# A change to a kernel

A Trainium2 kernel in raw Bass. Each change is traced through the code before it is run; then its result is given, and at the end why.

## The inputs

From the reference program:

~~~python
kernel_name = 'mk_cond_resid_d2_seqx_r2_552d44'
~~~

The reference program's inputs, by name, type and shape:

~~~text
x: float32 [4, 1024, 512]
itok_B_0_15: int32 [4]
itok_B_0_2: int32 [4]
L0_cond_fc1_w: float32 [2048, 512]
L0_cond_fc1_b: float32 [2048]
L0_cond_fc2_w: float32 [384, 2048]
L0_cond_fc2_b: float32 [384]
L0_cond_experts_w: float32 [16, 128, 2048]
L0_cond_experts_b: float32 [16, 128]
L1_cond_W1: float32 [512, 128]
L1_cond_b1: float32 [128]
L1_cond_v: float32 [128]
~~~

## The kernel

This version passes the check below. Parts that the changes do not touch are left out, as marked.

~~~python
import concourse.bass as bass
from concourse import mybir
from contextlib import ExitStack
NB, SEQ, D = 4, 1024, 512
HID, SHARED, PART = 2048, 384, 128
A = 128
P = 128
TT = 512
HC, DC, OC = HID // P, D // P, D // P
CH = SEQ // P
# ... lines 11 to 54 stand in the diff
        rows.append(x1_tasks(s))
    if t == 0 and kind == "loop":
        rows.append(pool_tasks(s))
# ... lines 58 to 98 stand in the diff
    with ctx:
        def sb(name, shape, dt=f32):
            return ctx.enter_context(nc.sbuf_tensor(name, shape, dt))
        def pb(name):
            return ctx.enter_context(nc.psum_tensor(name, [P, 512], f32))
        def sem(name):
            return ctx.enter_context(nc.semaphore(name))
        w1T = sb("w1T", [P, HC, D])
        w2T = sb("w2T", [P, HC, D])
        w1h, w1l = sb("w1h", [P, 2, D], f32r), sb("w1l", [P, 2, D], f32r)
        w2h, w2l = sb("w2h", [P, 2, D], f32r), sb("w2l", [P, 2, D], f32r)
# ... lines 110 to 116 stand in the diff
        W1h, W1l = sb("W1h", [P, DC, A], f32r), sb("W1l", [P, DC, A], f32r)
        Ph, Pl = sb("Ph", [P, CH, P], f32r), sb("Pl", [P, CH, P], f32r)
        Ws = sb("Ws", [P, CH, P], f32r)
        E4 = sb("E4", [P, CH, P], f32r)
# ... lines 121 to 123 left out
        ident = sb("ident", [P, P])
        ones2 = sb("ones2", [P, 2], f32r)
        ones8 = sb("ones8", [CH, P])
        rep = sb("rep", [CH, GROUPS, 32])
        K0, KS, KP, KC = (sb(n, [P, MW]) for n in ("K0", "KS", "KP", "KC"))
        kt = sb("kt", [P, MW])
        TM = sb("TM", [P, MW])
# ... lines 131 to 137 stand in the diff
        F8, G8 = sb("F8", [CH, P + 1]), sb("G8", [CH, P + 1])
        DG = sb("DG", [CH, CH])
        st = sb("st", [P, 2 * CH + 1])
        t88, m0 = sb("t88", [CH, CH]), sb("m0", [CH, P])
# ... lines 142 to 167 stand in the diff
        passed = sem("passed")
# ... lines 169 to 175 stand in the diff
                eng.wait_ge(s, value)
        def wait_used(eng, kind, b, pos):
            eng.wait_ge(bank_read[bank_of(kind, pos)], bank_turn(kind, b, pos) + 1)
        def gate(eng, s, value):
            wait(eng, s, value)
            eng.sem_inc(passed, 1)
# ... lines 182 to 186 left out
        def slot_no(b, t, s):
            return b * 2 * HC + (t * HC + s)
        def tile_before(b, t):
            return b * 2 + (t - 1)
        def batch_of(ap, b):
            return ap[bass.ds(b, 1)]
# ... lines 193 to 248 stand in the diff
            def link(ins):
                steps[0] += 1
                ins.then_inc(gstep, 1)
                pool.wait_ge(gstep, steps[0])
# ... lines 253 to 255 left out
                    out=ap, in_=ap, compare_op=ALU.not_equal if equal else ALU.is_ge, fill=fill,
                    base=k * base, pattern=[[k * coef, count]], channel_multiplier=k * cm)
# ... lines 258 to 268 stand in the diff
            link(nc.gpsimd.memset(E4[:, :, :].bitcast(f32), 0.0))
            link(nc.gpsimd.memset(F8[:, :], NEG))
            link(nc.gpsimd.memset(G8[:, :], NEG))
            for tile in (K0, KS, KP):
                link(nc.gpsimd.memset(tile[:, :], 0.0))
            link(nc.gpsimd.memset(KC[:, :], 0.0))
            for gr in range(GROUPS):
# ... lines 276 to 279 left out
            for gr in range(GROUPS):
                rows = slice(32 * gr, 32 * gr + 32)
# ... lines 282 to 298 left out
            def part(kind, b):
# ... lines 300 to 313 left out
                then(nc.gpsimd.tensor_scalar(kt[:, :], KS[:, :], tyf[:, 2:3], None, ALU.mult))
                then(nc.gpsimd.tensor_scalar(TM[:, :], KP[:, :], tyf[:, 1:2], None, ALU.mult))
                then(nc.gpsimd.tensor_tensor(TM[:, :], TM[:, :], kt[:, :], ALU.add))
# ... lines 317 to 324 stand in the diff
                            nc.gpsimd.tensor_tensor(oo[:, c % OUTS, :], oo[:, c % OUTS, :], xnl[:, c, :].bitcast(f32),
                                                    ALU.add).then_inc(row_sum, 1)
            run(pool, part)
        @block.tensor
        def _(pe):
            def three(ps, ah, al, bh, bl, first, last):
                nc.tensor.matmul(ps, ah, bh, start=first, stop=False)
                nc.tensor.matmul(ps, ah, bl, start=False, stop=False)
# ... lines 333 to 345 stand in the diff
                last.then_inc(fc1_done, 1)
            def fc2(b, t, s):
                ring, S = s % 2, slot_no(b, t, s)
                pe.wait_ge(w2lo, S + 1)
                pe.wait_ge(hlo, S + 1)
                for oc in range(OC):
                    if s == 0:
                        wait(pe, ysum, tile_before(b, t) * OC + (oc + 1))
# ... lines 354 to 371 stand in the diff
                        last = nc.tensor.transpose(bank[:, i * P:(i + 1) * P], x1T[:, i, c * P:(c + 1) * P], ident[:, :])
                elif task[0] == "attn":
                    if kind == "first":
                        pe.wait_ge(W1lo, 1)
                    for dc in range(DC):
                        pe.wait_ge(x1lo, T1 * OC + (dc + 1))
                        last = three(bank[:, :], W1h[:, dc, :], W1l[:, dc, :], xh[1 - t][:, dc, :], xl[1 - t][:, dc, :],
                                     dc == 0, dc == DC - 1)
                elif task[0] == "score":
                    wait_used(pe, kind, b, at(kind, t, ("attn",)))
                    if kind == "first":
                        pe.wait_ge(vz_done, 1)
                    for i in range(CT):
                        last = nc.tensor.matmul(bank[0:CH, 0:P], vz[:, (1 - t) * CT + i, :], th[:, i * P:(i + 1) * P],
                                                start=(i == 0), stop=(i == CT - 1))
                elif task[0] == "stats":
# ... lines 388 to 390 left out
                    last = nc.tensor.matmul(bank[:, 2 * CH:2 * CH + 1], rep[:, :, :].rearrange("c g k -> c (g k)"),
                                            F8[:, P:P + 1], start=True, stop=True)
                elif task[0] == "bc":
                    pe.wait_ge(chain, b * NCHAIN)
                    for i in range(CT):
                        c = task[1] * CT + i
                        last = nc.tensor.matmul(bank[:, i * P:(i + 1) * P], ident[0:CH, c:c + 1].to_broadcast([CH, P]),
                                                m8[:, :], start=True, stop=True)
                elif task[0] == "sums":
                    pe.wait_ge(Elo, b)
                    wait_used(pe, kind, b, at(kind, t, ("xn", CT - 1)))
                    for c in range(CH):
# ... lines 403 to 415 stand in the diff
                        last = nc.tensor.matmul(two, Ws[:, c, :], B1s[:, :], start=False, stop=True)
                elif task[0] == "pool":
                    c = task[1]
                    three(bank[:, :], Ph[:, c, :], Pl[:, c, :], xnh[:, c, :], xnl[:, c, :], True, False)
                    last = nc.tensor.matmul(bank[:, :], Ws[:, c, :], Bs[:, :], start=False, stop=True)
                last.then_inc(job_done, 1)
            def part(kind, b):
# ... lines 423 to 444 stand in the diff
            def hi(out_, in_):
# ... lines 446 to 471 stand in the diff
                    hi(xh[1 - t][:, oc, :], x1T[:, oc, :]).then_inc(x1hi, 1)
                elif task[0] == "xn":
                    if task[1] == 0 and t == 1 and kind == "loop":
                        wait_used(act, kind, b, at(kind, 0, ("pool", CH - 1)))
                    hi(xnh[:, (1 - t) * CT + task[1], :], bank[:, :]).then_inc(xnhi, 1)
                elif task[0] == "attn":
                    nc.scalar.activation(th[:, :], bank[:, :], ACT.Tanh, bias=bcol[:, R_B1:R_B1 + 1]
                                         ).then_inc(bank_read[bank_of(kind, pos)], 1)
                elif task[0] == "expE":
# ... lines 481 to 492 stand in the diff
                    hi(B1s[:, :], bank[:, 0:2]).then_inc(sumhi, 1)
            def part(kind, b):
                for t, s, early, late in BODIES[kind]:
                    if kind != "tail":
                        S, ring = slot_no(b, t, s), s % 2
                        split_w1(kind, b, t, s)
# ... lines 499 to 522 stand in the diff
            def lo(out_, in_, hi_):
                return nc.vector.tensor_tensor(out_, in_, hi_.bitcast(f32), ALU.subtract)
            def task_part(kind, b, t, task, pos):
# ... lines 526 to 551 stand in the diff
                elif task[0] == "x1":
                    oc = task[1]
                    dve.wait_ge(ysum, T1 * OC + (oc + 1))
                    nc.vector.tensor_tensor(x1T[:, oc, :], x1T[:, oc, :], xl[1 - t][:, oc, :].bitcast(f32),
                                            ALU.add).then_inc(x1_done, 1)
                elif task[0] == "x1lo":
                    oc = task[1]
                    dve.wait_ge(x1hi, T1 * OC + (oc + 1))
                    lo(xl[1 - t][:, oc, :], x1T[:, oc, :], xh[1 - t][:, oc, :]).then_inc(x1lo, 1)
                elif task[0] == "xn":
                    c = (1 - t) * CT + task[1]
                    dve.wait_ge(xnhi, T1 * CT + (task[1] + 1))
                    if task[1] == 0 and t == 1 and kind == "loop":
                        dve.wait_ge(row_sum, b * CH)
# ... lines 566 to 573 left out
                elif task[0] == "stats":
                    nc.vector.tensor_copy(st[:, :], bank[:, 0:2 * CH + 1]).then_inc(used, 1)
# ... lines 576 to 578 left out
                elif task[0] == "bc":
# ... lines 580 to 583 left out
                    half = slice(task[1] * TT, (task[1] + 1) * TT)
                    cross = TM[:, P + task[1] * CT:P + (task[1] + 1) * CT]
                    nc.vector.scalar_tensor_tensor(
                        Wf[:, half].rearrange("p (c n) -> p c n", c=CT), bank[:, :].rearrange("p (c n) -> p c n", c=CT),
                        st[:, 2 * CH:2 * CH + 1], cross.unsqueeze(2).to_broadcast([P, CT, P]), ALU.add, ALU.add
# ... lines 589 to 608 stand in the diff
                elif task[0] == "sums1":
# ... lines 610 to 625 stand in the diff
                ins.then_inc(chain, 1)
                dve.wait_ge(chain, b * NCHAIN + (number - NCHAIN))
            def maxima(b):
# ... lines 629 to 631 left out
                nc.vector.tensor_scalar(DG[:, :], ident[0:CH, 0:CH], F8[:, P:P + 1], None, ALU.mult).then_inc(chain, 1)
            def row_maxima(b):
                nc.vector.tensor_tensor(Ef[:, :], st[:, 0:CH], st[:, CH:2 * CH], ALU.subtract).then_inc(chain, 1)
# ... lines 635 to 637 left out
                link(nc.vector.scalar_tensor_tensor(m0[:, :], G8[:, 1:P + 1], TM[0:CH, NP_:NP_ + 1], m0[:, :],
                                                    ALU.add, ALU.max), b, 8)
                link(nc.vector.scalar_tensor_tensor(m0[:, :], F8[:, 0:P], TM[0:CH, NS:NS + 1], m0[:, :],
                                                    ALU.add, ALU.max), b, 9)
# ... lines 642 to 650 stand in the diff
                        nc.vector.tensor_copy(diagonal[:, ::CH + 1], bcol[:, R_V:R_V + 1].to_broadcast([P, CH])
                                              ).then_inc(vz_done, 1)
                    if kind != "tail":
                        S, ring = slot_no(b, t, s), s % 2
                        nxt = (s + 1) % HC
                        dve.wait_ge(w1hi, S + 2)
# ... lines 657 to 689 stand in the diff
    build(nc, *args)
    r = run_bass_kernel_spmd(nc, [arrays], core_ids=[0])
    return r.results[0]["out_x"]
~~~

## The check

Each version is built for the chip and then run in the instruction-level simulator with its race detector on. The run must end, and the outputs must be finite and agree with the reference within bounds. A version can fail by a data race, a semaphore race, a deadlock, NaN or inf, wrong values, a read of memory that it has not written, or a refusal by the build. The simulator fills memory that was never written with NaN and refuses most reads of bytes that still belong to an earlier tile.

## Change 1, to the kernel above

~~~diff
--- before.py
+++ after.py
@@ -11,44 +11,30 @@
 CT = TT // P
 NEG = -1.0e30
 GROUPS = 4
-RAW = 4
 OUTS = 4
+BC = CH // 2
 TRI = slice(0, P)
 CROSS = slice(P, P + CH)
 SEEN = slice(P + CH, P + 2 * CH)
 CNT = slice(P + 2 * CH, P + 3 * CH)
 NS, NP_, NC = P + 3 * CH, P + 3 * CH + 1, P + 3 * CH + 2
 MW = P + 3 * CH + 4
-R_FC1, R_FC2, R_EXP, R_B1, R_V = 0, HC, HC + SHARED // P, HC + SHARED // P + NB, HC + SHARED // P + NB + 1
-NBR = R_V + 1
-BANK = {"x", "w1", "w2", "xn", "attn", "score", "stats", "bc", "sums", "sums1", "den", "pool"}
-LOADED = {"x", "w1", "w2"}
-PROLOGUE = [("x", 0, 0, 0), ("x", 0, 0, 1), ("w1", 0), ("x", 0, 0, 2), ("x", 0, 0, 3), ("w1", 1)]
+R_FC1, R_FC2, R_B1, R_V, R_EXP = 0, HC, HC + SHARED // P, HC + SHARED // P + 1, HC + SHARED // P + 2
+NFIX, NBR = R_EXP, R_EXP + NB
+W1_LOADS = [(0, 1), (1, 2), (2, 4), (4, 8), (8, 12), (12, 16)]
+BANK = {"xn", "attn", "score", "stats", "bc", "sums", "sums1", "den", "pool"}
 def each(kind):
     return [(kind, oc) for oc in range(OC)]
 def x1_tasks(s):
     return {0: ([], each("ysum")), 1: ([], each("x1")), 2: (each("x1lo"), [("xn", 0)]), 3: ([("xn", 1)], [("attn",)]),
             4: ([("xn", 2)], [("xn", 3)]), 5: ([("score",)], [])}.get(s, ([], []))
 def pool_tasks(s):
-    return {6: ([("stats",)], []), 8: ([("bc", 0)], [("bc", 1)]), 9: ([], [("expE",), ("expPW",)]),
-            10: ([("sums",)], [("sums1",)]), 11: ([("den",)], []), 12: ([("pool", 0)], [("pool", 1)]),
-            13: ([("pool", 2)], [("pool", 3)]), 14: ([("pool", 4)], [("pool", 5)]),
+    return {6: ([("stats",)], []), 8: ([("bc", 0)], [("bc", 1)]), 9: ([], [("expE",), ("expPW", 0)]),
+            10: ([("sums",), ("expPW", 1)], [("sums1",)]), 11: ([("den", 0, CH)], []),
+            12: ([("pool", 0)], [("pool", 1)]), 13: ([("pool", 2)], [("pool", 3)]), 14: ([("pool", 4)], [("pool", 5)]),
             15: ([("pool", 6)], [("pool", 7)])}.get(s, ([], []))
 def load_tasks(kind, t, s):
-    x_ = lambda c: ("x", t, 1 - t, c)
-    if kind == "first" and t == 0:
-        w1 = [("w1", s + 2)] if s + 2 < HC else []
-        w2 = {0: [(0, 0), (1, 0), (2, 0), (3, 0)], 3: [(2, 1), (3, 1)]}.get(
-            s, [((s - 1) % 4, 1)] if s < 3 else [(s % 4, s // 4 + 1)] if s < 12 else [])
-        w2 = [("w2", ob, q, 0) for ob, q in w2]
-        late = {12: [x_(0)], 13: [x_(1)], 14: [x_(2)], 15: [x_(3)]}.get(s, [])
-        return w1 + w2[:len(w2) // 2], w2[len(w2) // 2:] + late
-    if t == 0:
-        ex = lambda q: ("w2", OC - 1, q, 0)
-        return {2: ([ex(1)], []), 5: ([], [x_(0)]), 6: ([], [x_(1)]), 7: ([ex(2)], [x_(2)]), 9: ([x_(3)], []),
-                11: ([], [ex(3)])}.get(s, ([], []))
-    return {5: ([], [x_(0)]), 6: ([x_(1)], []), 8: ([x_(2)], []), 10: ([x_(3)], []),
-            12: ([("w2", OC - 1, 0, 1)], [])}.get(s, ([], []))
+    return {5: ([], [("x", 0)]), 6: ([], [("x", 1)]), 7: ([("x", 2)], [("x", 3)])}.get(s, ([], []))
 def slot_tasks(kind, t, s):
     rows = [load_tasks(kind, t, s)]
     if t == 1 or kind == "loop":
@@ -58,41 +44,37 @@
     return sum((r[0] for r in rows), []), sum((r[1] for r in rows), [])
 TAIL_ORDER = [("ysum", 0), ("ysum", 1), ("x1", 0), ("ysum", 2), ("x1", 1), ("x1lo", 0), ("ysum", 3), ("x1", 2),
               ("x1lo", 1), ("x1", 3), ("x1lo", 2), ("x1lo", 3), ("attn",), ("xn", 0), ("score",), ("xn", 1), ("stats",),
-              ("expE",), ("xn", 2), ("xn", 3), ("sums",), ("sums1",), ("bc", 0), ("bc", 1), ("expPW",), ("den",)] + \
-             [("pool", c) for c in range(CH)]
+              ("expE",), ("xn", 2), ("xn", 3), ("bc", 0), ("bc", 1), ("sums",), ("sums1",), ("expPW", 0), ("expPW", 1),
+              ("den", 0, BC)] + [("pool", c) for c in range(BC)] + [("den", BC, CH)] + [("pool", c) for c in range(BC, CH)]
 def body(kind):
-    job = load = len(PROLOGUE) if kind == "first" else 0
+    job = 0
     out = []
     for t, s in [(0, 0)] if kind == "tail" else [(t, s) for t in range(2) for s in range(HC)]:
         rows = []
         for part in ([], TAIL_ORDER) if kind == "tail" else slot_tasks(kind, t, s):
             rows.append([])
             for task in part:
-                rows[-1].append((task, job, load))
+                rows[-1].append((task, job))
                 job += task[0] in BANK
-                load += task[0] in LOADED
         out.append((t, s, *rows))
-    return out, job, load
-FIRST, J0, L0 = body("first")
-LOOP, J, L = body("loop")
-TAIL, _, _ = body("tail")
-assert J % 2 == 0 and L % RAW == 0
+    return out, job
+FIRST, J0 = body("first")
+LOOP, J = body("loop")
+TAIL, _ = body("tail")
 BODIES = {"first": FIRST, "loop": LOOP, "tail": TAIL}
+JB, JB_TAIL = 2, 4
+assert J % JB == 0 and (J0 + (NB - 1) * J) % JB == 0
 def job_of(kind, b, pos):
     return pos if kind == "first" else b * J + (J0 - J + pos)
 def bank_of(kind, pos):
-    return pos % 2 if kind == "first" else (J0 + pos) % 2
+    return pos % JB_TAIL if kind == "tail" else (pos if kind == "first" else J0 + pos) % JB
 def bank_turn(kind, b, pos):
-    return pos // 2 if kind == "first" else b * (J // 2) + ((J0 + pos) // 2 - J // 2)
+    if kind == "tail":
+        return pos // JB_TAIL + ((J0 + (NB - 1) * J) // JB if pos % JB_TAIL < JB else 0)
+    return pos // JB if kind == "first" else b * (J // JB) + ((J0 + pos) // JB - J // JB)
 def at(kind, t, task):
-    return next(pos for tt, _, early, late in BODIES[kind] for k, pos, _ in early + late if tt == t and k == task)
-def at_before(t, task):
-    return at("loop", t, task) - J
-def raw_of(kind, pos):
-    return pos % RAW if kind == "first" else (L0 + pos) % RAW
-def raw_turn(kind, b, pos):
-    return pos // RAW if kind == "first" else b * (L // RAW) + ((L0 + pos) // RAW - L // RAW)
-def build(nc, x, tok_e, tok_t, fc1_w, fc1_b, fc2_w, fc2_b, exp_w, exp_b, W1, b1, v, out):
+    return next(pos for tt, _, early, late in BODIES[kind] for k, pos in early + late if tt == t and k == task)
+def build(nc, x, tok_e, tok_t, fc1_w, fc2_w, exp_w, exp_b, W1, biases, out):
     f32, f32r, i32 = mybir.dt.float32, mybir.dt.float32r, mybir.dt.int32
     ALU, ACT, AX = mybir.AluOpType, mybir.ActivationFunctionType, mybir.AxisListType
     ctx = ExitStack()
@@ -110,7 +92,7 @@
         xh = [sb(f"xh{i}", [P, DC, TT], f32r) for i in range(2)]
         xl = [sb(f"xl{i}", [P, DC, TT], f32r) for i in range(2)]
         x1T = sb("x1T", [P, OC, TT])
-        raw = sb("raw", [P, RAW, 512])
+        raw = sb("raw", [P, DC, TT])
         g = sb("g", [P, 2, TT])
         hh, hl = sb("hh", [P, 2, TT], f32r), sb("hl", [P, 2, TT], f32r)
         xnh, xnl = sb("xnh", [P, CH, D], f32r), sb("xnl", [P, CH, D], f32r)
@@ -131,7 +113,6 @@
         ty = sb("ty", [P, 1], i32)
         tyf = sb("tyf", [P, 4])
         cnti = sb("cnti", [P, 2 * CH], i32)
-        brow = sb("brow", [NBR, P])
         bcol = sb("bcol", [P, NBR])
         vz = sb("vz", [P, CH, CH])
         s8a, s8 = sb("s8a", [CH, P]), sb("s8", [CH, P])
@@ -142,26 +123,30 @@
         mc = sb("mc", [CH, 1])
         m8 = sb("m8", [CH, P])
         Ef = sb("Ef", [P, CH])
+        E1 = sb("E1", [P, GROUPS, 32], f32r)
         rd = sb("rd", [P, CH])
         Pf = x1T[:, 0:2, :].rearrange("p a n -> p (a n)")
         oo = x1T
+        xfull, last_rows = w1T[:, 0:CH, :], w1T[:, CH:2 * CH, :]
         Wf = x1T[:, 2:4, :].rearrange("p a n -> p (a n)")
         yb = [pb(f"y{i}") for i in range(OC)]
         hb = [pb(f"h{i}") for i in range(2)]
-        jb = [pb(f"j{i}") for i in range(2)]
-        raw_in = [sem(f"raw_in{i}") for i in range(RAW)]
+        jb = [pb(f"j{i}") for i in range(JB)] + hb
+        raw_in = [sem(f"raw_in{i}") for i in range(DC)]
+        w1_in = [sem(f"w1_in{i}") for i in range(len(W1_LOADS))]
+        w2_in, exp_in = [sem(f"w2_in{q}") for q in range(4)], [sem(f"exp_in{q}") for q in range(4)]
         bias_in, W1_in, type_in = sem("bias_in"), sem("W1_in"), sem("type_in")
         out_put = [sem(f"out_put{i}") for i in range(OUTS)]
         const_done, mask_done = sem("const_done"), sem("mask_done")
         gstep = sem("gstep")
-        bias_turned, bcol_done, vz_done = sem("bias_turned"), sem("bcol_done"), sem("vz_done")
+        vz_done = sem("vz_done")
         job_done = sem("job_done")
-        bank_read = [sem(f"bank_read{i}") for i in range(2)]
+        bank_read = [sem(f"bank_read{i}") for i in range(JB_TAIL)]
         fc1_done, fc2_done = sem("fc1_done"), sem("fc2_done")
         w1hi, w1lo, w2hi, w2lo = sem("w1hi"), sem("w1lo"), sem("w2hi"), sem("w2lo")
         W1hi, W1lo = sem("W1hi"), sem("W1lo")
         gelu_done, hhi, hlo = sem("gelu_done"), sem("hhi"), sem("hlo")
-        xhi, xnhi = sem("xhi"), sem("xnhi")
+        xhi, xlo, xnhi = sem("xhi"), sem("xlo"), sem("xnhi")
         ysum, x1_done, x1hi, x1lo = sem("ysum"), sem("x1_done"), sem("x1hi"), sem("x1lo")
         chain = sem("chain")
         exp_done = sem("exp_done")
@@ -169,7 +154,7 @@
         Ehi, Elo = sem("Ehi"), sem("Elo")
         PWhi, Plo, Wlo = sem("PWhi"), sem("Plo"), sem("Wlo")
         sumhi = sem("sumhi")
-        rd_done, row_sum = sem("rd_done"), sem("row_sum")
+        rd_done, row_sum, xfull_done = sem("rd_done"), sem("row_sum"), sem("xfull_done")
         NCHAIN, DIAG = 10, 3
         def wait(eng, s, value):
             if not (isinstance(value, int) and value <= 0):
@@ -193,56 +178,70 @@
         block = ctx.enter_context(nc.Block())
         @block.sync
         def _(sp):
-            order = {k: [r[0] for _, _, early, late in BODIES[k] for r in early + late if r[0][0] in LOADED] for k in ("first", "loop")}
-            order["first"] = PROLOGUE + order["first"]
-            def source(task, b):
-                if task[0] == "x":
-                    _, ahead, t, c = task
-                    rows = batch_of(x, (b + ahead) % NB)
-                    return rows[:, t * TT + c * P:t * TT + (c + 1) * P, :].rearrange("o p n -> (o p) n")
-                if task[0] == "w1":
-                    return fc1_w[task[1] * P:(task[1] + 1) * P, :]
-                _, ob, q, ahead = task
-                if ob < OC - 1:
-                    return fc2_w[ob * P:(ob + 1) * P, q * 512:(q + 1) * 512]
-                e = sp.value_load(batch_of(tok_e, (b + ahead) % NB).rearrange("(o n) -> o n", o=1),
-                                  min_val=0, max_val=exp_w.shape[0] - 1)
-                return batch_of(exp_w, e)[:, :, q * 512:(q + 1) * 512].rearrange("o p n -> (o p) n")
-            def load(kind, b, n):
-                slot = raw_of(kind, n)
-                sp.dma_start(raw[:, slot, :], source(order[kind][n], b)).then_inc(raw_in[slot], 16)
-            def follow(kind, b, pos, n):
-                gate(sp, job_done, job_of(kind, b, pos) + 1)
-                if n + RAW < len(order[kind]):
-                    load(kind, b, n + RAW)
-                else:
-                    load("loop", b + 1, n + RAW - len(order[kind]))
+            def load_x(kind, b, t, dc):
+                rows = batch_of(x, (b + t) % NB)
+                gate(sp, xlo, (b * 2 + t) * DC + (dc + 1))
+                sp.dma_start(raw[:, dc, :], rows[:, dc * P:(dc + 1) * P, (1 - t) * TT:(2 - t) * TT].rearrange("o p n -> (o p) n")
+                             ).then_inc(raw_in[dc], 16)
+            def load_expert(e, q):
+                sp.dma_start(w2T[:, 4 * q:4 * q + 4, SHARED:OC * P],
+                             batch_of(exp_w, e)[:, :, 4 * q:4 * q + 4, :].rearrange("o p c n -> (o p) c n")
+                             ).then_inc(exp_in[q], 16)
+            def expert_of(b):
+                return sp.value_load(batch_of(tok_e, b).rearrange("(o n) -> o n", o=1), min_val=0, max_val=exp_w.shape[0] - 1)
             def part(kind, b):
                 if kind != "first":
                     gate(sp, mask_done, b - 1)
                     sp.dma_start(ty[:, :], batch_of(tok_t, b - 1).rearrange("(o n) -> o n", o=1).to_broadcast([P, 1])
                                  ).then_inc(type_in, 16)
                 for t, s, early, late in BODIES[kind]:
-                    for task, pos, n in early + late:
-                        if task[0] in LOADED:
-                            follow(kind, b, pos, n)
+                    if s == 0 and kind != "tail":
+                        for dc in range(DC):
+                            load_x(kind, b, t, dc)
+                    for task, pos in early + late:
                         if task[0] == "pool":
                             c = task[1]
-                            gate(sp, row_sum, b * CH + (c + 1 - CH))
-                            sp.dma_start(batch_of(out, b - 1)[:, c * P:(c + 1) * P, :].rearrange("o p n -> (o p) n"),
-                                         oo[:, c % OUTS, :]).then_inc(out_put[c % OUTS], 16)
-            for n in range(RAW):
-                load("first", 0, n)
-            for n in range(len(PROLOGUE)):
-                follow("first", 0, n, n)
-                if n == 1:
-                    sp.dma_start(x1T[:, 0, :].rearrange("p (c a) -> p c a", c=DC),
-                                 W1.rearrange("(c p) a -> p c a", p=P)).then_inc(W1_in, 16)
+                            rows = last_rows[:, c, :] if kind == "tail" else oo[:, c % OUTS, :]
+                            if kind == "tail":
+                                sp.wait_ge(bank_read[bank_of(kind, pos)], bank_turn(kind, b, pos) + 1)
+                            else:
+                                gate(sp, row_sum, b * CH + (c + 1 - CH))
+                            sp.dma_start(batch_of(out, b - 1)[:, c * P:(c + 1) * P, :].rearrange("o p n -> (o p) n"), rows
+                                         ).then_inc(out_put[c % OUTS], 16)
+                    if t == 1 and s == 0:
+                        e = expert_of((b + 1) % NB)
+                    if t == 1 and s % 4 == 3:
+                        gate(sp, w2lo, slot_no(b, t, s) + 1)
+                        load_expert(e, s // 4)
+            def load_w1(n):
+                lo_, hi_ = W1_LOADS[n]
+                sp.dma_start(w1T[:, lo_:hi_, :], fc1_w[:, lo_:hi_, :]).then_inc(w1_in[n], 16)
+            def load_w2(q):
+                sp.dma_start(w2T[:, 4 * q:4 * q + 4, 0:SHARED], fc2_w[:, 4 * q:4 * q + 4, :]).then_inc(w2_in[q], 16)
+            for dc in range(DC):
+                sp.dma_start(raw[:, dc, :], x[0:1, dc * P:(dc + 1) * P, 0:TT].rearrange("o p n -> (o p) n")
+                             ).then_inc(raw_in[dc], 16)
+                if dc == 0:
+                    load_w1(0)
+            load_w1(1)
+            e = expert_of(0)
+            load_w2(0)
+            load_expert(e, 0)
+            load_w1(2)
+            load_w1(3)
+            for q in range(1, 4):
+                load_w2(q)
+                load_expert(e, q)
+                if q < 3:
+                    load_w1(3 + q)
+            sp.dma_start(x1T[:, 0, :], W1).then_inc(W1_in, 16)
             run(sp, part)
             for i in range(OUTS):
                 sp.wait_ge(out_put[i], 16 * NB * CH // OUTS)
-            for i in range(RAW):
-                sp.wait_ge(raw_in[i], 16 * len([n for n in range(L0 + (NB - 1) * L + RAW) if n % RAW == i]))
+            for i in range(DC):
+                sp.wait_ge(raw_in[i], 16 * (2 * NB + 1))
+            for q in range(4):
+                sp.wait_ge(exp_in[q], 16 * (NB + 1))
         @block.gpsimd
         def _(pool):
             steps = [0]
@@ -258,11 +257,10 @@
             link(nc.gpsimd.memset(ident[:, :], 0.0))
             mark(ident[:, :], -1, P, 1, equal=True, fill=1.0).then_inc(const_done, 1)
             pool.wait_ge(const_done, 1)
-            for r, src in ((R_FC1, fc1_b), (R_FC2, fc2_b), (R_B1, b1), (R_V, v)):
-                pool.dma_start(brow[r:r + src.shape[0] // P, :], src.rearrange("(c p) -> c p", p=P)).then_inc(bias_in, 16)
+            pool.dma_start(bcol[:, 0:NFIX], biases).then_inc(bias_in, 16)
             for b in range(NB):
                 e = pool.value_load(tok_e[b:b + 1].rearrange("(o n) -> o n", o=1), min_val=0, max_val=exp_b.shape[0] - 1)
-                pool.dma_start(brow[R_EXP + b:R_EXP + b + 1, :], batch_of(exp_b, e)).then_inc(bias_in, 16)
+                pool.dma_start(bcol[:, R_EXP + b:R_EXP + b + 1], batch_of(exp_b, e).rearrange("o p -> p o")).then_inc(bias_in, 16)
             link(nc.gpsimd.memset(ones8[:, :], 1.0))
             link(nc.gpsimd.memset(ones2[:, :].bitcast(f32), 1.0))
             link(nc.gpsimd.memset(vz[:, :, :], 0.0))
@@ -317,8 +315,14 @@
                 then(nc.gpsimd.tensor_scalar(kt[:, :], KC[:, :], tyf[:, 3:4], None, ALU.mult))
                 then(nc.gpsimd.tensor_tensor(TM[:, :], TM[:, :], kt[:, :], ALU.add))
                 nc.gpsimd.tensor_tensor(TM[:, :], TM[:, :], K0[:, :], ALU.add).then_inc(mask_done, 1)
+                if kind == "tail":
+                    for c in range(CH):
+                        wait_used(pool, kind, b, at(kind, 0, ("xn", c % CT)) if c >= CT else at(kind, 0, ("xn", 0)))
+                        nc.gpsimd.tensor_tensor(xfull[:, c, :], xnh[:, c, :].bitcast(f32), xnl[:, c, :].bitcast(f32),
+                                                ALU.add).then_inc(xfull_done, 1)
+                    return
                 for t, s, early, late in BODIES[kind]:
-                    for task, pos, _ in early + late:
+                    for task, pos in early + late:
                         if task[0] == "pool":
                             c = task[1]
                             wait_used(pool, kind, b, pos)
@@ -333,13 +337,11 @@
                 return nc.tensor.matmul(ps, al, bh, start=False, stop=last)
             def fc1(kind, b, t, s):
                 ring, S = s % 2, slot_no(b, t, s)
-                if s == 0:
-                    last_chunk = (at(kind, 0, ("x", 0, 1, CT - 1)) if t == 1 else
-                                  PROLOGUE.index(("x", 0, 0, CT - 1)) if kind == "first" else at_before(1, ("x", 1, 0, CT - 1)))
-                    wait_used(pe, kind, b, last_chunk)
                 pe.wait_ge(w1lo, S + 1)
                 wait(pe, gelu_done, S - 1)
                 for dc in range(DC):
+                    if s == 0:
+                        pe.wait_ge(xlo, (b * 2 + t) * DC + (dc + 1))
                     w = slice(dc * P, (dc + 1) * P)
                     last = three(hb[ring][:, :], w1h[:, ring, w], w1l[:, ring, w], xh[t][:, dc, :], xl[t][:, dc, :],
                                  dc == 0, dc == DC - 1)
@@ -354,18 +356,13 @@
                     w = slice(oc * P, (oc + 1) * P)
                     three(yb[oc][:, :], w2h[:, ring, w], w2l[:, ring, w], hh[:, ring, :], hl[:, ring, :],
                           s == 0, s == HC - 1).then_inc(fc2_done, 1)
-            def job(kind, b, t, task, pos, n):
+            def job(kind, b, t, task, pos):
                 if task[0] not in BANK:
                     return
                 bank = jb[bank_of(kind, pos)]
                 T1 = tile_before(b, t)
                 wait(pe, bank_read[bank_of(kind, pos)], bank_turn(kind, b, pos))
-                if task[0] in LOADED:
-                    r = raw_of(kind, n)
-                    pe.wait_ge(raw_in[r], raw_turn(kind, b, n) * 16 + 16)
-                    for i in range(4):
-                        last = nc.tensor.transpose(bank[:, i * P:(i + 1) * P], raw[:, r, i * P:(i + 1) * P], ident[:, :])
-                elif task[0] == "xn":
+                if task[0] == "xn":
                     c = task[1]
                     pe.wait_ge(x1_done, T1 * OC + OC)
                     for i in range(OC):
@@ -403,13 +400,14 @@
                         nc.tensor.matmul(bank[:, :], E4[:, c, :], xnh[:, c, :], start=(c == 0), stop=False)
                         last = nc.tensor.matmul(bank[:, :], E4[:, c, :], xnl[:, c, :], start=False, stop=(c == CH - 1))
                 elif task[0] == "sums1":
-                    for c in range(CH):
-                        last = nc.tensor.matmul(bank[:, 0:2], E4[:, c, :], ones2[:, :], start=(c == 0), stop=(c == CH - 1))
+                    last = nc.tensor.matmul(bank[:, 0:2], E1[:, :, :].rearrange("p g c -> p (g c)"), ones2[:, :],
+                                            start=True, stop=True)
                 elif task[0] == "den":
-                    pe.wait_ge(Plo, b)
-                    pe.wait_ge(Wlo, b)
+                    _, c0, c1 = task
+                    pe.wait_ge(Plo, b * 2 + (c1 // BC - 2))
+                    pe.wait_ge(Wlo, b * 2 + (c1 // BC - 2))
                     wait_used(pe, kind, b, at(kind, t, ("sums1",)))
-                    for c in range(CH):
+                    for c in range(c0, c1):
                         two = bank[:, 2 * c:2 * c + 2]
                         nc.tensor.matmul(two, Ph[:, c, :], ones2[:, :], start=True, stop=False)
                         nc.tensor.matmul(two, Pl[:, c, :], ones2[:, :], start=False, stop=False)
@@ -423,22 +421,17 @@
                 for t, s, early, late in BODIES[kind]:
                     if kind != "tail":
                         fc1(kind, b, t, s)
-                    if kind == "first" and t == 0 and s == 0:
-                        pe.wait_ge(bias_in, 16 * (4 + NB))
-                        nc.tensor.transpose(yb[0][:, 0:NBR], brow[:, :], ident[0:NBR, 0:NBR]).then_inc(bias_turned, 1)
-                    for task, pos, n in early:
-                        job(kind, b, t, task, pos, n)
+                    for task, pos in early:
+                        job(kind, b, t, task, pos)
                     if s > 0:
                         fc2(b, t, s - 1)
                     elif t == 1:
                         fc2(b, 0, HC - 1)
                     elif kind != "first":
                         fc2(b - 1, 1, HC - 1)
-                    for task, pos, n in late:
-                        job(kind, b, t, task, pos, n)
+                    for task, pos in late:
+                        job(kind, b, t, task, pos)
             pe.wait_ge(const_done, 1)
-            for n, task in enumerate(PROLOGUE):
-                job("first", 0, 0, task, n, n)
             run(pe, part)
         @block.scalar
         def _(act):
@@ -446,26 +439,27 @@
                 return nc.scalar.activation(out_, in_, ACT.Copy)
             def split_w1(kind, b, t, s):
                 nxt, S1 = (s + 1) % HC, slot_no(b, t, s + 1)
-                if kind == "first" and t == 0 and nxt:
-                    wait_used(act, kind, b, PROLOGUE.index(("w1", nxt)) if nxt < 2 else at(kind, 0, ("w1", nxt)))
+                first_use = [lo_ for lo_, _ in W1_LOADS]
+                if kind == "first" and t == 0 and nxt in first_use:
+                    act.wait_ge(w1_in[first_use.index(nxt)], 16)
                 wait(act, fc1_done, S1 - 1)
                 hi(w1h[:, nxt % 2, :], w1T[:, nxt, :]).then_inc(w1hi, 1)
             def split_w2(kind, b, t, s):
                 if t == 0 and s % 4 == 0:
-                    if kind == "loop" and s == 0:
-                        wait_used(act, kind, b, at_before(1, ("w2", OC - 1, 0, 1)))
-                    else:
-                        wait_used(act, kind, b, at(kind, 0, ("w2", OC - 1, s // 4, 0)))
+                    if kind == "first":
+                        act.wait_ge(w2_in[s // 4], 16)
+                    act.wait_ge(exp_in[s // 4], b * 16 + 16)
                 wait(act, fc2_done, (slot_no(b, t, s) - 2) * OC + OC)
                 hi(w2h[:, s % 2, :], w2T[:, s, :]).then_inc(w2hi, 1)
             def task_part(kind, b, t, task, pos):
                 T1 = tile_before(b, t)
                 bank = jb[bank_of(kind, pos)]
-                if task[0] in ("x", "xn", "attn", "sums", "sums1"):
+                if task[0] in ("xn", "attn", "sums", "sums1"):
                     act.wait_ge(job_done, job_of(kind, b, pos) + 1)
                 if task[0] == "x":
-                    _, _, tt, c = task
-                    hi(xh[tt][:, :, c * P:(c + 1) * P], bank[:, :].rearrange("p (d n) -> p d n", d=DC)).then_inc(xhi, 1)
+                    dc = task[1]
+                    act.wait_ge(raw_in[dc], (b * 2 + t) * 16 + 32)
+                    hi(xh[1 - t][:, dc, :], raw[:, dc, :]).then_inc(xhi, 1)
                 elif task[0] == "x1":
                     oc = task[1]
                     act.wait_ge(x1_done, T1 * OC + (oc + 1))
@@ -481,12 +475,14 @@
                     act.wait_ge(chain, b * NCHAIN + (DIAG + 1 - NCHAIN))
                     nc.scalar.activation(Ef[:, :], Ef[:, :], ACT.Exp).then_inc(exp_done, 1)
                 elif task[0] == "expPW":
-                    wait_used(act, kind, b, at(kind, t, ("bc", 1)))
+                    h = task[1]
+                    wait_used(act, kind, b, at(kind, t, ("bc", h)))
+                    half, cs = slice(h * TT, (h + 1) * TT), slice(h * BC, (h + 1) * BC)
                     for tile in (Pf, Wf):
-                        nc.scalar.activation(tile, tile, ACT.Exp).then_inc(exp_done, 1)
+                        nc.scalar.activation(tile[:, half], tile[:, half], ACT.Exp).then_inc(exp_done, 1)
                     for i, (part_, full) in enumerate(((Ph, Pf), (Ws, Wf))):
-                        act.wait_ge(exp_done, b * 3 - 1 + i)
-                        hi(part_[:, :, :].rearrange("p c n -> p (c n)"), full).then_inc(PWhi, 1)
+                        act.wait_ge(exp_done, b * 5 + (2 * h + i - 3))
+                        hi(part_[:, cs, :].rearrange("p c n -> p (c n)"), full[:, half]).then_inc(PWhi, 1)
                 elif task[0] == "sums":
                     hi(Bs[:, :], bank[:, :]).then_inc(sumhi, 1)
                 elif task[0] == "sums1":
@@ -499,24 +495,24 @@
                         act.wait_ge(fc1_done, S + 1)
                         wait(act, hlo, S - 1)
                         if kind == "first" and t == 0 and s == 0:
-                            act.wait_ge(bcol_done, 1)
+                            act.wait_ge(bias_in, 16 * (1 + NB))
                         nc.scalar.activation(g[:, ring, :], hb[ring][:, :], ACT.Gelu,
                                              bias=bcol[:, R_FC1 + s:R_FC1 + s + 1]).then_inc(gelu_done, 1)
                         wait(act, fc2_done, (S - 2) * OC + OC)
                         act.wait_ge(gelu_done, S + 1)
                         hi(hh[:, ring, :], g[:, ring, :]).then_inc(hhi, 1)
-                        if kind != "first" or t == 1:
-                            split_w2(kind, b, t, s)
-                    for task, pos, _ in early + late:
+                        split_w2(kind, b, t, s)
+                    if kind == "first" and t == 0 and s == HC // 2:
+                        act.wait_ge(W1_in, 16)
+                        hi(W1h[:, :, :].rearrange("p c a -> p (c a)"), x1T[:, 0, :]).then_inc(W1hi, 1)
+                    for task, pos in early + late:
                         task_part(kind, b, t, task, pos)
-                    if kind == "first" and t == 0:
-                        split_w2(kind, b, t, s)
-            for n, task in enumerate(PROLOGUE):
-                task_part("first", 0, 0, task, n)
-            wait_used(act, "first", 0, PROLOGUE.index(("w1", 0)))
-            hi(w1h[:, 0, :], w1T[:, 0, :]).then_inc(w1hi, 1)
-            act.wait_ge(W1_in, 16)
-            hi(W1h[:, :, :].rearrange("p c a -> p (c a)"), x1T[:, 0, :]).then_inc(W1hi, 1)
+            for dc in range(DC):
+                act.wait_ge(raw_in[dc], 16)
+                hi(xh[0][:, dc, :], raw[:, dc, :]).then_inc(xhi, 1)
+                if dc == 0:
+                    act.wait_ge(w1_in[0], 16)
+                    hi(w1h[:, 0, :], w1T[:, 0, :]).then_inc(w1hi, 1)
             run(act, part)
         @block.vector
         def _(dve):
@@ -526,26 +522,20 @@
                 T1 = tile_before(b, t)
                 bk = bank_of(kind, pos)
                 bank, used = jb[bk], bank_read[bk]
-                if task[0] in ("w1", "w2", "score", "stats", "bc", "den", "pool"):
+                if task[0] in ("score", "stats", "bc", "den", "pool"):
                     dve.wait_ge(job_done, job_of(kind, b, pos) + 1)
                 if task[0] == "x":
-                    _, _, tt, c = task
-                    in_prologue = kind == "first" and pos < len(PROLOGUE)
-                    dve.wait_ge(xhi, c + 1 if in_prologue else b * 2 * CT + ((t + 1) * CT + c + 1))
-                    where = (slice(None), slice(None), slice(c * P, (c + 1) * P))
-                    lo(xl[tt][where], bank[:, :].rearrange("p (d n) -> p d n", d=DC), xh[tt][where]).then_inc(used, 1)
-                elif task[0] == "w1":
-                    nc.vector.tensor_copy(w1T[:, task[1], :], bank[:, :]).then_inc(used, 1)
-                elif task[0] == "w2":
-                    _, ob, q, _ = task
-                    nc.vector.tensor_copy(w2T[:, 4 * q:4 * q + 4, ob * P:(ob + 1) * P],
-                                          bank[:, :].rearrange("p (d n) -> p d n", d=4)).then_inc(used, 1)
+                    dc = task[1]
+                    dve.wait_ge(xhi, (b * 2 + t) * DC + (DC + dc + 1))
+                    lo(xl[1 - t][:, dc, :], raw[:, dc, :], xh[1 - t][:, dc, :]).then_inc(xlo, 1)
                 elif task[0] == "ysum":
                     oc = task[1]
                     bias = (bcol[:, R_FC2 + oc:R_FC2 + oc + 1] if oc < OC - 1 else
                             bcol[:, bass.ds(b + (R_EXP + t - 1), 1)])
                     if t == 1 and kind == "loop":
                         dve.wait_ge(out_put[oc], b * (16 * CH // OUTS))
+                    if kind == "first":
+                        dve.wait_ge(W1lo, 1)
                     dve.wait_ge(fc2_done, T1 * HC * OC + ((HC - 1) * OC + oc + 1))
                     nc.vector.scalar_tensor_tensor(x1T[:, oc, :], yb[oc][:, :], bias, xh[1 - t][:, oc, :].bitcast(f32),
                                                    ALU.add, ALU.add).then_inc(ysum, 1)
@@ -589,20 +579,25 @@
                     ).then_inc(used, 1)
                 elif task[0] == "expE":
                     diagonal = E4[:, :, :].rearrange("p c n -> p (c n)")
-                    dve.wait_ge(exp_done, b * 3 - 2)
+                    dve.wait_ge(exp_done, b * 5 - 4)
+                    nc.vector.tensor_copy(E1[:, 0:GROUPS - 1, 0:CH], Ef[:, :].unsqueeze(1).to_broadcast([P, GROUPS - 1, CH]))
                     for gr in range(GROUPS - 1):
                         last = nc.vector.tensor_copy(diagonal[:, 32 * gr:32 * gr + (CH - 1) * (P + 1) + 1:P + 1], Ef[:, :])
                     last.then_inc(Ehi, 1)
                     dve.wait_ge(Ehi, b)
                     gr = GROUPS - 1
+                    lo(E1[:, gr, 0:CH], Ef[:, :], E1[:, 0, 0:CH])
                     lo(diagonal[:, 32 * gr:32 * gr + (CH - 1) * (P + 1) + 1:P + 1], Ef[:, :],
                        diagonal[:, 0:(CH - 1) * (P + 1) + 1:P + 1]).then_inc(Elo, 1)
                 elif task[0] == "expPW":
-                    dve.wait_ge(PWhi, b * 2 - 1)
-                    lo(Pl[:, :, :].rearrange("p c n -> p (c n)"), Pf, Ph[:, :, :].rearrange("p c n -> p (c n)")).then_inc(Plo, 1)
-                    dve.wait_ge(PWhi, b * 2)
-                    third = Ws[64:96, :, :].rearrange("p c n -> p (c n)")
-                    lo(third, Wf[64:96, :], third).then_inc(Wlo, 1)
+                    h = task[1]
+                    half, cs = slice(h * TT, (h + 1) * TT), slice(h * BC, (h + 1) * BC)
+                    dve.wait_ge(PWhi, b * 4 + (2 * h - 3))
+                    lo(Pl[:, cs, :].rearrange("p c n -> p (c n)"), Pf[:, half], Ph[:, cs, :].rearrange("p c n -> p (c n)")
+                       ).then_inc(Plo, 1)
+                    dve.wait_ge(PWhi, b * 4 + (2 * h - 2))
+                    third = Ws[64:96, cs, :].rearrange("p c n -> p (c n)")
+                    lo(third, Wf[64:96, half], third).then_inc(Wlo, 1)
                 elif task[0] == "sums":
                     dve.wait_ge(sumhi, b * 2 - 1)
                     lo(Bs[32:64, :], bank[32:64, :], Bs[32:64, :]).then_inc(used, 1)
@@ -610,16 +605,22 @@
                     dve.wait_ge(sumhi, b * 2)
                     lo(B1s[32:64, :], bank[32:64, 0:2], B1s[32:64, :]).then_inc(used, 1)
                 elif task[0] == "den":
-                    nc.vector.tensor_tensor(rd[:, :], bank[:, 0:2 * CH].rearrange("p (c k) -> p c k", k=2)[:, :, 0],
-                                            TM[:, CNT], ALU.mult).then_inc(used, 1)
+                    cs = slice(task[1], task[2])
+                    nc.vector.tensor_tensor(rd[:, cs], bank[:, 2 * task[1]:2 * task[2]].rearrange("p (c k) -> p c k", k=2)[:, :, 0],
+                                            TM[:, CNT][:, cs], ALU.mult).then_inc(used, 1)
                     wait_used(dve, kind, b, pos)
-                    nc.vector.reciprocal(rd[:, :], rd[:, :]).then_inc(rd_done, 1)
+                    nc.vector.reciprocal(rd[:, cs], rd[:, cs]).then_inc(rd_done, 1)
                 elif task[0] == "pool":
                     c = task[1]
-                    if c >= OUTS:
+                    if c >= OUTS and kind != "tail":
                         dve.wait_ge(out_put[c % OUTS], b * (16 * CH // OUTS) + 16 * (c // OUTS - CH // OUTS))
-                    if c == 0:
-                        dve.wait_ge(rd_done, b)
+                    if c == 0 or kind == "tail" and c == BC:
+                        dve.wait_ge(rd_done, b + c // BC)
+                    if kind == "tail":
+                        dve.wait_ge(xfull_done, c + 1)
+                        nc.vector.scalar_tensor_tensor(last_rows[:, c, :], bank[:, :], rd[:, c:c + 1], xfull[:, c, :],
+                                                       ALU.mult, ALU.add).then_inc(used, 1)
+                        return
                     nc.vector.scalar_tensor_tensor(oo[:, c % OUTS, :], bank[:, :], rd[:, c:c + 1], xnh[:, c, :].bitcast(f32),
                                                    ALU.mult, ALU.add).then_inc(used, 1)
             def link(ins, b, number):
@@ -642,9 +643,6 @@
                 nc.vector.tensor_scalar(m8[:, :], m0[:, :], mc[:, :], -1.0, ALU.max, ALU.mult).then_inc(chain, 1)
             def part(kind, b):
                 for t, s, early, late in BODIES[kind]:
-                    if kind == "first" and t == 0 and s == 0:
-                        dve.wait_ge(bias_turned, 1)
-                        nc.vector.tensor_copy(bcol[:, :], yb[0][:, 0:NBR]).then_inc(bcol_done, 1)
                     if kind == "first" and t == 1 and s == 0:
                         dve.wait_ge(const_done, 2)
                         diagonal = vz[:, :, :].rearrange("p c n -> p (c n)")
@@ -657,33 +655,42 @@
                         lo(w1l[:, nxt % 2, :], w1T[:, nxt, :], w1h[:, nxt % 2, :]).then_inc(w1lo, 1)
                         dve.wait_ge(hhi, S + 1)
                         lo(hl[:, ring, :], g[:, ring, :], hh[:, ring, :]).then_inc(hlo, 1)
-                        if kind != "first" or t == 1:
-                            split_w2(S, s)
-                    for task, pos, _ in early + late:
+                        split_w2(S, s)
+                    if kind == "first" and t == 0 and s == HC // 2:
+                        dve.wait_ge(W1hi, 1)
+                        lo(W1l[:, :, :].rearrange("p c a -> p (c a)"), x1T[:, 0, :], W1h[:, :, :].rearrange("p c a -> p (c a)")
+                           ).then_inc(W1lo, 1)
+                    for task, pos in early + late:
                         task_part(kind, b, t, task, pos)
-                    if kind == "first" and t == 0:
-                        split_w2(S, s)
             def split_w2(S, s):
                 dve.wait_ge(w2hi, S + 1)
                 lo(w2l[:, s % 2, :], w2T[:, s, :], w2h[:, s % 2, :]).then_inc(w2lo, 1)
-            for n, task in enumerate(PROLOGUE):
-                task_part("first", 0, 0, task, n)
-            dve.wait_ge(w1hi, 1)
-            lo(w1l[:, 0, :], w1T[:, 0, :], w1h[:, 0, :]).then_inc(w1lo, 1)
-            dve.wait_ge(W1hi, 1)
-            lo(W1l[:, :, :].rearrange("p c a -> p (c a)"), x1T[:, 0, :], W1h[:, :, :].rearrange("p c a -> p (c a)")
-               ).then_inc(W1lo, 1)
+            for dc in range(DC):
+                dve.wait_ge(xhi, dc + 1)
+                lo(xl[0][:, dc, :], raw[:, dc, :], xh[0][:, dc, :]).then_inc(xlo, 1)
+                if dc == 0:
+                    dve.wait_ge(w1hi, 1)
+                    lo(w1l[:, 0, :], w1T[:, 0, :], w1h[:, 0, :]).then_inc(w1lo, 1)
             run(dve, part)
-_INS = ["x", "itok_B_0_15", "itok_B_0_2", "L0_cond_fc1_w", "L0_cond_fc1_b", "L0_cond_fc2_w", "L0_cond_fc2_b",
-        "L0_cond_experts_w", "L0_cond_experts_b", "L1_cond_W1", "L1_cond_b1", "L1_cond_v"]
 def kernel(**inputs):
     import numpy as np
     import concourse.bacc as bacc
     from concourse.bass_utils import run_bass_kernel_spmd
+    by = {name: np.asarray(a) for name, a in inputs.items()}
+    columns = lambda a: a.reshape(-1, P).T
+    fc1_w = by["L0_cond_fc1_w"].reshape(HC, P, DC, P).transpose(3, 0, 2, 1).reshape(P, HC, D)
+    fc2_w = by["L0_cond_fc2_w"].reshape(SHARED, HC, P).transpose(2, 1, 0)
+    exp_w = by["L0_cond_experts_w"].reshape(-1, PART, HC, P).transpose(0, 3, 2, 1)
+    laid_out = {
+        "x": by["x"].transpose(0, 2, 1), "itok_B_0_15": by["itok_B_0_15"], "itok_B_0_2": by["itok_B_0_2"],
+        "fc1_w": fc1_w, "fc2_w": fc2_w, "experts_w": exp_w, "experts_b": by["L0_cond_experts_b"],
+        "W1": by["L1_cond_W1"].reshape(DC, P, A).transpose(1, 0, 2).reshape(P, DC * A),
+        "biases": np.concatenate([columns(by[n]) for n in ("L0_cond_fc1_b", "L0_cond_fc2_b", "L1_cond_b1", "L1_cond_v")], 1),
+    }
     nc = bacc.Bacc("TRN2", target_bir_lowering=False, num_devices=1)
     arrays, args = {}, []
-    for name in _INS:
-        a = np.ascontiguousarray(inputs[name])
+    for name, a in laid_out.items():
+        a = np.ascontiguousarray(a)
         arrays[f"in_{name}"] = a
         args.append(nc.dram_tensor(f"in_{name}", a.shape, mybir.dt.from_np(a.dtype), kind="ExternalInput").ap())
     args.append(nc.dram_tensor("out_x", (NB, SEQ, D), mybir.dt.float32, kind="ExternalOutput").ap())
~~~

### Trace

1. Hunks in order.
 - Constants: `RAW`, `BANK` load kinds and `PROLOGUE` go. `BC`, `NFIX` and `W1_LOADS` come. Bias columns are reordered, `expPW` is split into halves, and `den` carries a range.
 - Bodies: load counting goes. `JB, JB_TAIL = 2, 4`; the tail rotates over four banks.
 - Buffers: `raw` becomes [P, DC, TT], `brow` goes, `E1` [P, 4, 32] f32r comes, `xfull` and `last_rows` alias `w1T`, and `jb` gains `hb`.
 - Semaphores: `w1_in`, `w2_in`, `exp_in`, `xlo` and `xfull_done` come; `bias_turned` and `bcol_done` go.
 - SP: x arrives already transposed, weights are loaded directly, and tail output is sent from `last_rows`.
 - Pool: biases go straight into `bcol`; the tail builds `xfull`.
 - PE: load transposes go, `sums1` is one matmul on `E1`, and `den` runs over a range.
 - ACT and DVE: x is split from `raw`, W1 is split at slot 8, `expPW` runs in halves, `E1` is written, and the tail pool changes.
 - Host: layouts.

2. Space. `raw` was 4*512*4 = 8 KiB and remains so. `brow` gave back P*4 = 512 B and `E1` takes 4*32*4 = 512 B. PSUM stays at 4 + 2 + 2 banks. Nothing grows.

3. x through `raw`. Is `raw[:, dc, :]` overwritten before both halves read it? SP runs `gate(sp, xlo, (b * 2 + t) * DC + (dc + 1))`. The prologue gives xlo 4. For b=0, t=0 the gates are 1..4 (prologue reads), and for b=1, t=1 they are 13..16. The increment is on the DVE `lo`, which waits on `xhi`, so the ACT read is covered too. ACT waits `raw_in[dc]` for `(b*2+t)*16+32`: 32 at the first reload, 144 at b=3, t=1. The final wait 16*(2*4+1) = 144 agrees.

4. `xh[1-t]` overwrite at slots 5 to 7. Could PE still be reading it for `attn`? ACT waits `job_done` of `attn` at slot 3 before its own x task, and DVE's `lo` follows `xhi`. `fc1` waits `xlo` for (b*2+t)*4+dc+1, its own tile. Ordered.

5. Expert weights. The SP gate on `w2lo`, `slot_no(b,1,s)+1` at s = 3, 7, 11, 15, covers the four chunks being replaced. ACT waits `exp_in[s // 4]` for b*16+16: 16 at b=0, 32 at b=1 after one reload. The final wait is 80 = 16*(4+1). Only columns 384:512 are rewritten. `w2_in` and `w1_in` are single loads, and `first_use` is [0,1,2,4,8,12], so each wait stands before the first chunk of its load. SP issues all of these without a gate, so no cycle arises.

6. Biases. `biases` has 16+3+1+1 = 21 columns = `NFIX`, in the order of the R_ indices. Expert columns are 21..24. ACT waits 16*5 before the first Gelu. DVE reads `bcol` only after `hhi`, which follows that Gelu. Ordered.

7. W1 in `x1T[:, 0, :]`. DVE's `W1lo` waits `W1hi`, and the first `ysum` writes `x1T` after `dve.wait_ge(W1lo, 1)`. Closed.

8. Bank counts. Loop jobs: t=0 has 6 plus stats, 2 bc, sums, sums1, den and 8 pool = 20; t=1 has 6. J = 26, J0 = 6 and the total before the tail is 84. Banks 0 and 1 enter the tail at turn 42, which is what `bank_turn` adds. Banks 2 and 3 start at 0. Tail pos 2 (`score`) writes `hb[0]`. Is a Gelu still reading there? `fc2(b - 1, 1, HC - 1)` comes first on PE and waits `hlo`, which follows the last Gelu. Closed.

9. Half counts. `exp_done` is 5 a batch: expE at 5b-4, the halves at 5b-3..5b, matching `b * 5 + (2 * h + i - 3)`. `PWhi` is 4 a batch: waits 4b-3, 4b-2, 4b-1, 4b. `Plo` and `Wlo` are 2 a batch: the loop `den` waits 2b, the tail 2b-1 then 2b. `rd_done` enters the tail at 3; the waits are 4 and 5. The `Pf` lines of `bc` are left out, so that half's writer is not confirmed here.

10. Tail output. `xfull` overwrites `w1T[:, 0:8]`. The last split read (nxt = 0) is by ACT, then by DVE after `w1hi`, and pool waits a tail `xn` bank read beyond that. Chunks 4..7 wait their own `xn`. `last_rows` is written by DVE after its own last `w1T` read. SP waits `bank_read` at turn+1 before each store. The sums of `out_put` reach 128. No race is seen.

11. `E1`: who writes which bytes? DVE writes `E1[:, 0:GROUPS - 1, 0:CH]`, then `lo(E1[:, gr, 0:CH], ...)` with gr = 3. CH is 8, so columns 0..7 of each 32-wide group are written. PE reads `E1[:, :, :].rearrange("p g c -> p (g c)")`: all 128 columns. Who writes columns 8..31 of each group, 96 in total?
 The printed memsets cover `E4`, `F8`, `G8`, `K0`, `KS`, `KP`, `KC`, `ones8`, `ones2`, `vz` and `ident`. `E1` is a name that this change introduces, and no added line fills it. Left-out lines are unchanged, so they cannot name this new tensor. The old form read `E4`, which has `link(nc.gpsimd.memset(E4[:, :, :].bitcast(f32), 0.0))`; that zero did not move with the read.

12. Do those columns matter? By the Trainium skill's "TensorE: Matmul & The Clock Gate", a matmul gives `lhsT.T @ rhs`, so stationary column m gives output partition m. Partitions 8..31, 40..63, 72..95 and 104..127 of `bank[:, 0:2]` are therefore sums over never-written bytes, which the simulator holds as NaN.
 ACT then copies all partitions with `hi(B1s[:, :], bank[:, 0:2])`, and DVE computes the difference on 32:64. `den` contracts all 128 partitions in `matmul(two, Ws[:, c, :], B1s[:, :], ...)`. Even a zero in `Ws` times NaN is NaN, so every `two` becomes NaN. `rd` follows through the product and the reciprocal, and the pool step multiplies each output row by `rd[:, c:c + 1]`. No mask stands between.

13. Ordering of `E1` itself: PE's `sums` waits `Elo`, which follows both `E1` writes on DVE. So the defect is the missing fill, not a race. It is met at b = 1, t = 0, slot 10, on every schedule.

14. Weighing. The counts, banks and new loads close. The padding of `E1` is certain: it is read unwritten by `sums1` and reaches every output row as NaN. A report naming the unwritten read is the nearest alternative label. Since the memory is filled with NaN and the value travels through PSUM into `rd`, the forecast is NaN on the way.

Verdict before the run: it produces NaN or inf (chance of passing: 4 in 100).

### Result

The version read memory that it had not written, or went out of bounds.

~~~text
RuntimeError: Attempt to read data for sbuf tensor E1 (id: 58) accessed memory that's partially uninitialized
~~~

## Trying a fix

Step 11 already found this fault. The message names `E1` as partially uninitialized: `sums1` reads 128 columns, DVE writes 4 * 8 = 32, and 96 stay unwritten. The repair must supply the zeros once, beside the `E4` memset, since DVE rewrites only columns `0:CH`.

~~~diff
--- before.py
+++ after.py
@@ -266,4 +266,5 @@
             link(nc.gpsimd.memset(vz[:, :, :], 0.0))
             link(nc.gpsimd.memset(E4[:, :, :].bitcast(f32), 0.0))
+            link(nc.gpsimd.memset(E1[:, :, :].bitcast(f32), 0.0))
             link(nc.gpsimd.memset(F8[:, :], NEG))
             link(nc.gpsimd.memset(G8[:, :], NEG))
~~~

All 128 stationary columns are then written, and the padding gives zero sums, as with `E4`. `link` waits for its own `gstep` count, so the memset ends before later Pool work. DVE writes `E1` after its `const_done` wait for 2, which likely follows these memsets in left-out lines. No buffer grows. The remaining risk is a second fault after the first `sums1`, such as in the tail banks or the aliases of `w1T`; the counts recounted there agree. Chance of passing: 87 in 100.

The patched version passed the check.

The patch cures the fault: the padding of `E1` now holds zeros before `sums1` reads it, and the check passes (not run on a chip). The fill runs once, `link` adds one `gstep` increment and its wait on Pool, and the one-matmul `sums1` stays, so nothing of the change is given up. The forecast guessed at left-out lines for the place of the second `const_done` increment. The pass agrees with that guess but does not print those lines.

## Why change 1 failed

The rule that decides the case comes from the check itself: an ordinary matmul's read of SBUF memory that was never written is refused at the read. Before the change, `sums1` read `E4`, whose bytes outside the written diagonals were protected by `link(nc.gpsimd.memset(E4[:, :, :].bitcast(f32), 0.0))`.

On a chip (not run), leftover bytes would reach `B1s` and the contraction with `Ws`. If `Ws` is zero on those partitions, finite leftovers would vanish and NaN or inf would not; the lines that decide this are left out, so harm is possible but not settled.

The trace in hindsight. The trace found the right cause in step 11, but its verdict named the wrong manner of failure. Step 14 is false in "reaches every output row as NaN" and in "the forecast is NaN on the way": the simulator refused the read of `E1` itself, so the run ended before any NaN reached an output. Its "nearest alternative label", the unwritten read, is what happened.

The other numbers recount correctly: 84 jobs and turn 42, `raw_in` 144, `exp_in` 80, 21 bias columns, `out_put` 128. Step 9 left the `Pf` writer open on left-out lines. The patched version passes with that part unchanged, so the check found no fault there, nor in the banks, `xfull` or the tail stores.

To carry over. When an operand moves to a new padded tensor, compare the elements written with all the elements read. Where some are read that no other instruction writes, check that the fill of the old tensor has a counterpart for the new one.
